# A change to a kernel

A Trainium2 kernel in Tile for eight cores. Each change is traced through the code before it is run; then its result is given, and at the end why.

## The inputs

From the reference program:

~~~python
kernel_name = 'mk_seq_preln_d1_jaxref_r4_3fe075'
~~~

The reference program's inputs, by name, type and shape, before any split over the cores:

~~~text
L0_attn_inputs: bfloat16 [16, 512, 256]
L0_attn_W_qkv: bfloat16 [256, 4096]
L0_attn_W_out: bfloat16 [2048, 256]
L0_ffn_U1: bfloat16 [256, 64]
L0_ffn_V1: bfloat16 [64, 1024]
L0_ffn_b1: bfloat16 [1024]
L0_ffn_U2: bfloat16 [1024, 64]
L0_ffn_V2: bfloat16 [64, 256]
L0_ffn_b2: bfloat16 [256]
~~~

## The kernel

This version passes the check below.

~~~python
import math
import numpy as np
import concourse.bass as bass
import concourse.tile as tile
from concourse import mybir
from concourse.libnrt import PhysicalAddress
from concourse.replica_groups import get_dma_mask_from_physical, logical_to_physical_core_id
FP = mybir.dt.float32
BF = mybir.dt.bfloat16
ACT = mybir.ActivationFunctionType
ALU = mybir.AluOpType
NB, S, D = 2, 512, 256
NH, NKV, HD = 32, 16, 64
NG = 8
EPS = 1e-5
def input_shard_spec():
    return {"L0_attn_inputs": (("core_a", "core_b", "hbm"), None, None)}
def _slopes():
    base = 2.0 ** (-(2.0 ** (-(math.log2(NH) - 3))))
    return (base ** np.arange(1, NH + 1, dtype=np.float32)).astype(np.float32)
def kernel(tc: tile.TileContext, ins: dict, outs: list) -> None:
    nc = tc.nc
    x_in = ins["L0_attn_inputs"]
    wqkv = ins["L0_attn_W_qkv"]
    wout = ins["L0_attn_W_out"]
    out = outs[0]
    slopes = _slopes()
    p = np.arange(128, dtype=np.float32)
    bias_np = np.zeros((128, NH * 4), np.float32)
    for h in range(NH):
        for d in range(4):
            bias_np[:, h * 4 + d] = slopes[h] * (p - 56.0 - 128.0 * d)
    bias_dr = nc.inline_tensor(bias_np, name="alibi_bias_tab")
    cst_dr = nc.inline_tensor(np.eye(128, dtype=np.float32), name="const_tab")
    from contextlib import ExitStack
    with ExitStack() as es:
        cpool = es.enter_context(tc.tile_pool(name="cpool", bufs=1))
        wpool = es.enter_context(tc.tile_pool(name="wpool", bufs=1))
        qkpool = es.enter_context(tc.tile_pool(name="qkpool", bufs=3))
        apool = es.enter_context(tc.tile_pool(name="apool", bufs=1))
        spool = es.enter_context(tc.tile_pool(name="spool", bufs=2))
        ppool = es.enter_context(tc.tile_pool(name="ppool", bufs=4))
        fpool = es.enter_context(tc.tile_pool(name="fpool", bufs=2))
        ps_sc = es.enter_context(tc.tile_pool(name="ps_sc", bufs=2, space=bass.MemoryType.PSUM))
        ps_r = es.enter_context(tc.tile_pool(name="ps_r", bufs=4, space=bass.MemoryType.PSUM))
        x_sb = cpool.tile([128, 8, D], BF, name="x_sb")
        for b in range(2):
            eng = (nc.sync, nc.scalar)[b]
            eng.dma_start(out=x_sb[:, b * 4 : b * 4 + 4, :], in_=x_in[b, :, :].rearrange("(t p) d -> p t d", p=128))
        ident = cpool.tile([128, 128], BF, name="ident")
        nc.gpsimd.dma_start(out=ident[:], in_=cst_dr[:, :])
        btab = cpool.tile([128, NH * 4], FP, name="btab")
        nc.gpsimd.dma_start(out=btab[:], in_=bias_dr[:, :])
        nhalf = cpool.tile([128, 8], FP, name="nhalf")
        nc.gpsimd.memset(nhalf[:], -0.5)
        wq = wpool.tile([128, 4, 2048], BF, name="wq", offset=0)
        wk = wpool.tile([128, 4, 1024], BF, name="wk", offset=16384)
        wv = wpool.tile([128, 4, 1024], BF, name="wv", offset=24576)
        def load_w(dst, n0, n1, c0, eng):
            for half in range(2):
                eng.dma_start(
                    out=dst[64 * half : 64 * half + 64, :, n0:n1],
                    in_=wqkv[:, c0 + n0 : c0 + n1].rearrange("(c p) n -> p c n", p=64),
                )
        load_w(wk, 0, 256, 2048, nc.scalar)
        load_w(wq, 0, 256, 0, nc.sync)
        load_w(wv, 0, 256, 3072, nc.scalar)
        load_w(wq, 256, 2048, 0, nc.sync)
        load_w(wk, 256, 1024, 2048, nc.sync)
        load_w(wv, 256, 1024, 3072, nc.sync)
        wo = cpool.tile([128, 24, D], BF, name="wo")
        for half in range(2):
            nc.sync.dma_start(
                out=wo[64 * half : 64 * half + 64, :, :], in_=wout[0 : 24 * HD, :].rearrange("(h p) n -> p h n", p=64)
            )
        wo2 = cpool.tile([128, 2, 2, D], BF, name="wo2")
        for gg in range(2):
            for s in range(2):
                r0 = (24 + 4 * gg + 2 * s) * HD
                nc.sync.dma_start(
                    out=wo2[64 * s : 64 * s + 64, gg, :, :], in_=wout[r0 : r0 + 2 * HD, :].rearrange("(r p) n -> p r n", p=64)
                )
        u1 = cpool.tile([128, 2, 64], BF, name="u1")
        nc.sync.dma_start(out=u1[:], in_=ins["L0_ffn_U1"][:, :].rearrange("(k p) r -> p k r", p=128))
        v1 = cpool.tile([65, 1024], BF, name="v1")
        nc.sync.dma_start(out=v1[0:64, :], in_=ins["L0_ffn_V1"][:, :])
        nc.sync.dma_start(out=v1[64:65, :], in_=ins["L0_ffn_b1"][:].rearrange("(o n) -> o n", o=1))
        u2 = cpool.tile([128, 8, 64], BF, name="u2")
        nc.sync.dma_start(out=u2[:], in_=ins["L0_ffn_U2"][:, :].rearrange("(f p) r -> p f r", p=128))
        v2 = cpool.tile([65, D], BF, name="v2")
        nc.sync.dma_start(out=v2[0:64, :], in_=ins["L0_ffn_V2"][:, :])
        nc.sync.dma_start(out=v2[64:65, :], in_=ins["L0_ffn_b2"][:].rearrange("(o n) -> o n", o=1))
        def ln(src, ntile, dst, tag):
            mv = spool.tile([128, ntile, 2], FP, name="mv_" + tag)
            for i in range(ntile):
                st = spool.tile([128, 6], FP, name="st_" + tag)
                nc.vector.bn_stats(out=st[:], in_=src(i))
                nc.vector.bn_aggr(out=mv[:, i, :], in_=st[:])
            rs = spool.tile([128, ntile], FP, name="rs_" + tag)
            ve = spool.tile([128, ntile], FP, name="ve_" + tag)
            nc.vector.tensor_scalar(out=ve[:], in0=mv[:, :, 1], scalar1=EPS, scalar2=None, op0=ALU.add)
            nc.gpsimd.tensor_tensor(out=rs[:], in0=ve[:], in1=nhalf[:, 0:ntile], op=ALU.pow)
            for i in range(ntile):
                nc.vector.tensor_scalar(
                    out=dst(i), in0=src(i), scalar1=mv[:, i, 0:1], scalar2=rs[:, i : i + 1],
                    op0=ALU.subtract, op1=ALU.mult,
                )
        xn = cpool.tile([128, 8, D], BF, name="xn")
        xnT = cpool.tile([128, 4, S], BF, name="xnT")
        pt1 = [ps_r.tile([128, 2, S], BF, name="pt%d" % i, tag="rot") for i in range(2)]
        for b in range(2):
            ln(lambda i: x_sb[:, b * 4 + i, :], 4, lambda i: xn[:, b * 4 + i, :], "ln1")
            lo, hi = 64 * b, 64 * b + 64
            for t in range(4):
                for c in range(4):
                    nc.tensor.transpose(
                        out=pt1[c // 2][lo:hi, c % 2, t * 128 : (t + 1) * 128],
                        in_=xn[:, b * 4 + t, c * 64 : c * 64 + 64], identity=ident,
                    )
        nc.vector.tensor_copy(out=xnT[:, 0:2, :], in_=pt1[0][:])
        nc.scalar.copy(out=xnT[:, 2:4, :], in_=pt1[1][:])
        qk, vt, wg = {}, {}, {}
        def reorder(g, lo_eng, hi_eng):
            t = qkpool.tile([128, 4, 3, 2, 64], BF, name="wg", tag="wg", bufs=2)
            wg[g] = t
            kv = wk[64:128, :, g * 128 : (g + 1) * 128].rearrange("p c (s n) -> p c s n", n=64)
            for s in range(2):
                hi_eng(out=t[64:128, :, 2, s, :], in_=kv[:, :, 1 - s, :])
            for s in range(2):
                w = wq[:, :, g * 256 + s * 128 : g * 256 + s * 128 + 128].rearrange("p c (r n) -> p c r n", n=64)
                lo_eng(out=t[0:64, :, 0:2, s, :], in_=w[0:64])
                hi_eng(out=t[64:128, :, 0:2, 1 - s, :], in_=w[64:128])
        def proj_qk(g, r):
            if g not in qk:
                qk[g] = qkpool.tile([128, 3, 2, S], BF, name="qk", tag="qk")
            pb = [ps_r.tile([128, S], FP, name="pqk%d" % i, tag="rot") for i in range(2)]
            def step(c0, c1):
                for c in range(c0, c1):
                    for hf in range(2):
                        lo, hi = 64 * hf, 64 * hf + 64
                        if r == 2 and hf == 0:
                            w = wk[lo:hi, c, g * 128 : (g + 1) * 128]
                        else:
                            w = wg[g][lo:hi, c, r, :, :].rearrange("p s n -> p (s n)")
                        nc.tensor.matmul(pb[hf][:], lhsT=w, rhs=xnT[lo:hi, c, :], start=(c == 0), stop=(c == 3))
            step(0, 2)
            yield
            step(2, 4)
            for hf in range(2):
                eng = nc.scalar.copy if g == 0 and hf == 1 and r != 1 else nc.vector.tensor_copy
                eng(out=qk[g][:, r, hf, :], in_=pb[hf][:])
            yield
        def proj_v(g):
            vt[g] = qkpool.tile([128, 2, 4, 2, 65], BF, name="vt", tag="vt", bufs=4)
            nc.gpsimd.memset(vt[g][:, :, :, :, 64:65], 1.0)
            pb = [ps_r.tile([128, 4, 128], FP, name="pv%d" % i, tag="rot") for i in range(2)]
            def step(t0, t1):
                for t in range(t0, t1):
                    for c in range(4):
                        for hf in range(2):
                            lo, hi = 64 * hf, 64 * hf + 64
                            nc.tensor.matmul(
                                pb[hf][:, t, :], lhsT=xnT[lo:hi, c, t * 128 : (t + 1) * 128],
                                rhs=wv[lo:hi, c, g * 128 : (g + 1) * 128], start=(c == 0), stop=(c == 3),
                            )
            step(0, 2)
            yield
            step(2, 4)
            for hf in range(2):
                nc.vector.tensor_copy(
                    out=vt[g][:, hf, :, :, 0:64], in_=pb[hf][:].rearrange("p t (a n) -> p t a n", n=64)
                )
            yield
        def proj(g):
            yield from proj_qk(g, 2)
            yield from proj_qk(g, 0)
            yield from proj_qk(g, 1)
            yield from proj_v(g)
        def layout(i0, i1):
            spans, idx, o = {}, {}, 0
            for d in range(4):
                js = [j for j in range(4) if i0 <= j + d < i1]
                spans[d] = (o, js)
                for j in js:
                    idx[(j, j + d)] = o
                    o += 1
            return spans, idx
        PIECES = {"full": (0, 4, ((0,), (1,), (2, 3))), "lo": (0, 2, ((0, 1),)), "hi": (2, 4, ((0, 2), (1, 3)))}
        def scores(pt, spec, piece):
            i0, i1, tiles = PIECES[piece]
            spans, _ = layout(i0, i1)
            same = spec[0][3] == spec[1][3]
            for dl in tiles:
                sc = ps_sc.tile([128, 2, S], FP, name="sc", tag="sc")
                off = 0
                parts = []
                for d in dl:
                    o, js = spans[d]
                    for k, j in enumerate(js):
                        for hf in range(2):
                            lo, hi = 64 * hf, 64 * hf + 64
                            g, r, sl, h = spec[hf]
                            nc.tensor.matmul(
                                sc[:, hf, off + k * 128 : off + (k + 1) * 128],
                                lhsT=qk[g][lo:hi, 2, sl, j * 128 : (j + 1) * 128],
                                rhs=qk[g][lo:hi, r, sl, (j + d) * 128 : (j + d + 1) * 128],
                                start=True, stop=True,
                            )
                    parts.append((d, off, o, len(js)))
                    off += len(js) * 128
                for d, po, o, n in parts:
                    for hs in ((slice(0, 2),) if same else (slice(0, 1), slice(1, 2))):
                        h = spec[hs.start][3]
                        nc.scalar.activation(
                            out=pt[:, hs, o : o + n, :],
                            in_=sc[:, hs, po : po + n * 128].rearrange("p s (j q) -> p s j q", q=128),
                            func=ACT.Exp, bias=btab[:, h * 4 + d : h * 4 + d + 1], scale=0.125,
                        )
                    if d == 0:
                        nc.gpsimd.affine_select(
                            out=pt[:, :, o : o + n, :], in_=pt[:, :, o : o + n, :], pattern=[[0, 2], [0, n], [1, 128]],
                            compare_op=ALU.is_ge, fill=0.0, base=0, channel_multiplier=-1,
                        )
                yield
        rl = cpool.tile([128, NH, 2, 4], FP, name="rl")
        def av(pt, s, g, hh, b, odst, piece):
            a = hh // 2
            h = 4 * g + hh
            i0, i1, _ = PIECES[piece]
            ni = i1 - i0
            _, idx = layout(i0, i1)
            u = ps_r.tile([128, ni, 65], FP, name="u", tag="rot")
            for i in range(i0, i1):
                for j in range(i + 1):
                    nc.tensor.matmul(
                        u[:, i - i0, :], lhsT=pt[:, s, idx[(j, i)], :], rhs=vt[g][:, b, j, a, :],
                        start=(j == 0), stop=(j == i),
                    )
            nc.vector.reciprocal(out=rl[:, h, b, i0:i1], in_=u[:, :, 64])
            nc.vector.tensor_tensor(
                out=odst, in0=u[:, :, 0:64], in1=rl[:, h, b, i0:i1].unsqueeze(2).broadcast_to([128, ni, 64]), op=ALU.mult
            )
        att = apool.tile([128, 24, S], BF, name="att")
        att2 = apool.tile([128, 2, 4, S], BF, name="att2")
        yacc = cpool.tile([128, 8, D], FP, name="yacc")
        def outproj_main(tp, k):
            i0 = [b * 4 + 2 * tp for b in range(2)]
            pb = [ps_r.tile([128, 2, D], FP, name="po%d" % i, tag="rot") for i in range(2)]
            for kk in range(2):
                t = 2 * tp + kk
                for h in range(24):
                    for b in range(2):
                        lo, hi = 64 * b, 64 * b + 64
                        nc.tensor.matmul(
                            pb[b][:, kk, :], lhsT=att[lo:hi, h, t * 128 : (t + 1) * 128], rhs=wo[lo:hi, h, :],
                            start=(h == 0), stop=(h == 23),
                        )
                    if h % 8 == 7 and not (kk == 1 and h == 23):
                        yield
            for b in range(2):
                nc.vector.tensor_tensor(
                    out=yacc[:, i0[b] : i0[b] + 2, :], in0=pb[b][:], in1=x_sb[:, i0[b] : i0[b] + 2, :], op=ALU.add
                )
            yield
        def run(gen, n=1):
            for _ in range(n):
                if next(gen, "end") == "end":
                    return
        def chain(gens):
            for x in gens:
                yield from x
        reorder(0, nc.gpsimd.tensor_copy, nc.scalar.copy)
        run(proj_qk(0, 2), 100)
        run(proj_qk(0, 0), 100)
        reorder(1, nc.gpsimd.tensor_copy, nc.gpsimd.tensor_copy)
        fills = chain([proj_qk(0, 1), proj_v(0)] + [proj(g) for g in range(1, NG)])
        nfill = 4 + 8 * (NG - 1)
        done = 0
        pts = {}
        osb = {}
        def av_main(n):
            g, hh = n // 4, n % 4
            if hh == 0:
                osb[g] = spool.tile([128, 4, 4, 2, 64], BF, name="osb", tag="osb")
            for b in range(2):
                av(pts[n], b ^ (hh // 2), g, hh, b, osb[g][:, hh, :, b, :], "full")
            if hh == 3:
                nc.sync.dma_start_transpose(
                    out=att[:, 4 * g : 4 * g + 4, :].rearrange("p h (i q) -> p (h i) q", q=128),
                    in_=osb[g][:].rearrange("p h i b d -> p (h i b d)"),
                )
        for n in range(24):
            g, hh = n // 4, n % 4
            if hh == 0 and g + 2 < NG:
                reorder(g + 2, nc.gpsimd.tensor_copy, nc.gpsimd.tensor_copy)
            a, r = hh // 2, hh % 2
            pts[n] = ppool.tile([128, 2, 10, 128], BF, name="P", tag="P")
            sc = scores(pts[n], [(g, r, a ^ hf, n) for hf in range(2)], "full")
            for k in range(2):
                run(sc)
                want = -(-(2 * n + k + 1) * nfill // 48)
                run(fills, want - done)
                done = want
            run(sc, 2)
            if n > 0:
                av_main(n - 1)
        TOK = {0: (0, 0, 4), 1: (1, 0, 2), 2: (1, 2, 4)}
        NAME = {0: "full", 1: "lo", 2: "hi"}
        def scores_tail(pc, q):
            b = TOK[pc][0]
            gg, r = q // 2, q % 2
            pts[(pc, q)] = ppool.tile([128, 2, 10, 128], BF, name="P", tag="P")
            return scores(
                pts[(pc, q)], [(6 + gg, r, b, 24 + 4 * gg + 2 * (hf ^ b) + r) for hf in range(2)], NAME[pc]
            )
        def av_tail(pc, q):
            b, i0, i1 = TOK[pc]
            ni = i1 - i0
            gg, r = q // 2, q % 2
            o2 = spool.tile([128, ni, 2, 64], BF, name="o2", tag="o2_%d" % ni)
            for s in range(2):
                av(pts[(pc, q)], s ^ b, 6 + gg, 2 * s + r, b, o2[:, :, s, :], NAME[pc])
            dst = att2[:, b, q, i0 * 128 : i1 * 128]
            if q < 3:
                nc.sync.dma_start_transpose(
                    out=dst.rearrange("p (i q) -> p i q", q=128), in_=o2[:].rearrange("p i s d -> p (i s d)")
                )
            else:
                pt = ps_r.tile([128, ni * 128], BF, name="pto", tag="rot")
                for i in range(ni):
                    nc.tensor.transpose(
                        out=pt[:, i * 128 : (i + 1) * 128], in_=o2[:, i, :, :].rearrange("p s d -> p (s d)"), identity=ident
                    )
                nc.vector.tensor_copy(out=dst, in_=pt[:])
        ysb = [fpool.tile([128, TOK[pc][2] - TOK[pc][1], D], BF, name="ysb%d" % pc, bufs=1) for pc in range(3)]
        pTs = {}
        def tail_a(pc):
            b, t0, t1 = TOK[pc]
            nt = t1 - t0
            xn2 = fpool.tile([128, nt, D], BF, name="xn2", tag="xn2_%d" % nt)
            for tp in range(nt // 2):
                po = ps_r.tile([128, 2, D], FP, name="po", tag="rot")
                for kk in range(2):
                    t = t0 + 2 * tp + kk
                    for q in range(4):
                        nc.tensor.matmul(
                            po[:, kk, :], lhsT=att2[:, b, q, t * 128 : (t + 1) * 128], rhs=wo2[:, q // 2, q % 2, :],
                            start=(q == 0), stop=(q == 3),
                        )
                i0 = b * 4 + t0 + 2 * tp
                nc.vector.tensor_tensor(out=yacc[:, i0 : i0 + 2, :], in0=po[:], in1=yacc[:, i0 : i0 + 2, :], op=ALU.add)
                ln(lambda i: yacc[:, i0 + i, :], 2, lambda i: xn2[:, 2 * tp + i, :], "ln2")
                yield
            xT = fpool.tile([128, 2, nt * 128], BF, name="xT", tag="xT%d" % nt)
            pt = ps_r.tile([128, 2, nt, 128], BF, name="pt2", tag="rot")
            for i in range(nt):
                for k in range(2):
                    nc.tensor.transpose(out=pt[:, k, i, :], in_=xn2[:, i, k * 128 : (k + 1) * 128], identity=ident)
            nc.vector.tensor_copy(out=xT[:], in_=pt[:].rearrange("p k i q -> p k (i q)"))
            yield
            pp = ps_r.tile([64, nt * 128], FP, name="pp", tag="rot")
            for k in range(2):
                nc.tensor.matmul(pp[:], lhsT=u1[:, k, :], rhs=xT[:, k, :], start=(k == 0), stop=(k == 1))
            nc.vector.tensor_copy(out=pTs[pc][0:64, :], in_=pp[:])
            yield
        for pc in range(3):
            nt = TOK[pc][2] - TOK[pc][1]
            pTs[pc] = fpool.tile([65, nt * 128], BF, name="pT%d" % pc, bufs=1)
            nc.gpsimd.memset(pTs[pc][64:65, :], 1.0)
        qTs = {}
        for pc in range(3):
            nt = TOK[pc][2] - TOK[pc][1]
            qTs[pc] = fpool.tile([65, nt * 128], BF, name="qT%d" % pc, bufs=1)
            nc.gpsimd.memset(qTs[pc][64:65, :], 1.0)
        def tail_b(pc):
            b, t0, t1 = TOK[pc]
            n = (t1 - t0) * 128
            nf = 1024 // n
            hT = fpool.tile([128, 8, n], BF, name="hT", tag="hT%d" % n, bufs=512 // n)
            for fp in range(8 // nf):
                hp = ps_sc.tile([128, nf, n], FP, name="hp", tag="sc")
                for q in range(nf):
                    f = nf * fp + q
                    nc.tensor.matmul(hp[:, q, :], lhsT=v1[:, f * 128 : (f + 1) * 128], rhs=pTs[pc][:], start=True, stop=True)
                nc.scalar.activation(out=hT[:, nf * fp : nf * fp + nf, :], in_=hp[:], func=ACT.Gelu_apprx_tanh)
                yield
            qp = ps_r.tile([64, n], FP, name="qp", tag="rot")
            for f in range(8):
                nc.tensor.matmul(qp[:], lhsT=u2[:, f, :], rhs=hT[:, f, :], start=(f == 0), stop=(f == 7))
            nc.vector.tensor_copy(out=qTs[pc][0:64, :], in_=qp[:])
            yield
            for tp in range((t1 - t0) // 2):
                yp = ps_r.tile([128, 2, D], FP, name="yp", tag="rot")
                for k in range(2):
                    i = 2 * tp + k
                    nc.tensor.matmul(yp[:, k, :], lhsT=qTs[pc][:, i * 128 : (i + 1) * 128], rhs=v2[:], start=True, stop=True)
                i0 = b * 4 + t0 + 2 * tp
                nc.vector.tensor_tensor(
                    out=ysb[pc][:, 2 * tp : 2 * tp + 2, :], in0=yp[:], in1=yacc[:, i0 : i0 + 2, :], op=ALU.add
                )
            yield
        om = chain(outproj_main(tp, 0) for tp in range(2))
        a0, a1, a2 = (tail_a(pc) for pc in range(3))
        b0, b1, b2 = (tail_b(pc) for pc in range(3))
        plan = {
            (0, 0): [[om], []], (0, 1): [[om], [om, om]], (0, 2): [[om], [om, om]], (0, 3): [[om], [om, om]],
            (1, 0): [[om]], (1, 1): [[om]], (1, 2): [[om]], (1, 3): [[]],
            (2, 0): [[a0], [a0]], (2, 1): [[a1], [a0]], (2, 2): [[a0], [a1]], (2, 3): [[a1], []],
        }
        prev = None
        for pc in range(3):
            for q in range(4):
                sc = scores_tail(pc, q)
                for grp in plan[(pc, q)]:
                    run(sc)
                    for x in grp:
                        run(x)
                run(sc, 4)
                if prev is None:
                    av_main(23)
                else:
                    av_tail(*prev)
                prev = (pc, q)
        run(b0, 2)
        av_tail(2, 3)
        for x in (a2, b0, b0, a2, b1, a2, b1, b2, b0, b2, b1, b0, b1):
            run(x)
        run(b2, 100)
        for x in (om, a0, a1, a2, b0, b1):
            run(x, 100)
        land = [
            wpool.tile([128, 8, TOK[pc][2] - TOK[pc][1], D], BF, name="land%d" % pc, offset=o * 16384 // 2)
            for pc, o in ((0, 0), (1, 2), (2, 3))
        ]
        with tc.collective(replica_groups=[list(range(8))], shared_outs=[x[:] for x in land], sems=3) as cc:
            for arm in tc.SwitchCoreId([mybir.EngineType.Pool, mybir.EngineType.SP], n=128):
                rank = arm.logical % 8
                root_phys = logical_to_physical_core_id(arm.logical - rank, arm.node_id_4)
                if rank == 0:
                    total = 0
                    cc.wait_entry_barrier(synchronizes=[x[:] for x in land])
                    for r in range(1, 8):
                        sp = logical_to_physical_core_id(arm.logical + r, arm.node_id_4)
                        total += bin(get_dma_mask_from_physical(sp, root_phys)).count("1")
                    for pc in range(3):
                        b, t0, t1 = TOK[pc]
                        def dst(r):
                            return out[2 * r + b, t0 * 128 : t1 * 128, :].rearrange("(t p) d -> p t d", p=128)
                        nc.sync.dma_start(out=dst(0), in_=ysb[pc][:])
                        cc.wait_inc(cc.sems[pc], total, acquire=[land[pc][:]])
                        for r in range(1, 8):
                            nc.sync.dma_start(out=dst(r), in_=land[pc][:, r])
                else:
                    pa = PhysicalAddress.from_phys(root_phys, node_id=arm.node_id_4)
                    for pc in range(3):
                        cc.remote_dma(
                            land[pc][:, rank].rearrange("p t d -> p (t d)"), ysb[pc][:].rearrange("p t d -> p (t d)"),
                            remote_sem=cc.sems[pc], pid=pa.pnc, routing_id=pa.rid,
                            dma_engine_mask=get_dma_mask_from_physical(arm.pa.phys, root_phys),
                        )
~~~

## The check

Each version is built for the chip and then run in the instruction-level simulator with its race detector on. The run must end, and the outputs must be finite and agree with the reference within bounds. A version can fail by a data race, a semaphore race, a deadlock, NaN or inf, wrong values, a read of memory that it has not written, or a refusal by the build. The simulator fills memory that was never written with NaN and refuses most reads of bytes that still belong to an earlier tile. Tile gives a tile its slot at its first write; tiles of one tag take their slots in the order in which the code first writes them, while other ready work may be reordered; a deadlock over slots is found when the kernel is built.

## Change 1, to the kernel above

~~~diff
--- before.py
+++ after.py
@@ -90,7 +90,7 @@
         v2 = cpool.tile([65, D], BF, name="v2")
         nc.sync.dma_start(out=v2[0:64, :], in_=ins["L0_ffn_V2"][:, :])
         nc.sync.dma_start(out=v2[64:65, :], in_=ins["L0_ffn_b2"][:].rearrange("(o n) -> o n", o=1))
-        def ln(src, ntile, dst, tag):
+        def ln_stats(src, ntile, tag):
             mv = spool.tile([128, ntile, 2], FP, name="mv_" + tag)
             for i in range(ntile):
                 st = spool.tile([128, 6], FP, name="st_" + tag)
@@ -100,11 +100,15 @@
             ve = spool.tile([128, ntile], FP, name="ve_" + tag)
             nc.vector.tensor_scalar(out=ve[:], in0=mv[:, :, 1], scalar1=EPS, scalar2=None, op0=ALU.add)
             nc.gpsimd.tensor_tensor(out=rs[:], in0=ve[:], in1=nhalf[:, 0:ntile], op=ALU.pow)
+            return mv, rs
+        def ln_apply(src, ntile, dst, mv, rs):
             for i in range(ntile):
                 nc.vector.tensor_scalar(
                     out=dst(i), in0=src(i), scalar1=mv[:, i, 0:1], scalar2=rs[:, i : i + 1],
                     op0=ALU.subtract, op1=ALU.mult,
                 )
+        def ln(src, ntile, dst, tag):
+            ln_apply(src, ntile, dst, *ln_stats(src, ntile, tag))
         xn = cpool.tile([128, 8, D], BF, name="xn")
         xnT = cpool.tile([128, 4, S], BF, name="xnT")
         pt1 = [ps_r.tile([128, 2, S], BF, name="pt%d" % i, tag="rot") for i in range(2)]
@@ -246,17 +250,17 @@
         def outproj_main(tp, k):
             i0 = [b * 4 + 2 * tp for b in range(2)]
             pb = [ps_r.tile([128, 2, D], FP, name="po%d" % i, tag="rot") for i in range(2)]
-            for kk in range(2):
+            for kk, h0, h1 in ((0, 0, 8), (0, 8, 16), (0, 16, 24), (1, 0, 8), (1, 8, 16), (1, 16, 24)):
                 t = 2 * tp + kk
-                for h in range(24):
+                for h in range(h0, h1):
                     for b in range(2):
                         lo, hi = 64 * b, 64 * b + 64
                         nc.tensor.matmul(
                             pb[b][:, kk, :], lhsT=att[lo:hi, h, t * 128 : (t + 1) * 128], rhs=wo[lo:hi, h, :],
                             start=(h == 0), stop=(h == 23),
                         )
-                    if h % 8 == 7 and not (kk == 1 and h == 23):
-                        yield
+                if (kk, h0) != (1, 16):
+                    yield
             for b in range(2):
                 nc.vector.tensor_tensor(
                     out=yacc[:, i0[b] : i0[b] + 2, :], in0=pb[b][:], in1=x_sb[:, i0[b] : i0[b] + 2, :], op=ALU.add
@@ -304,130 +308,149 @@
             run(sc, 2)
             if n > 0:
                 av_main(n - 1)
-        TOK = {0: (0, 0, 4), 1: (1, 0, 2), 2: (1, 2, 4)}
-        NAME = {0: "full", 1: "lo", 2: "hi"}
-        def scores_tail(pc, q):
-            b = TOK[pc][0]
-            gg, r = q // 2, q % 2
-            pts[(pc, q)] = ppool.tile([128, 2, 10, 128], BF, name="P", tag="P")
-            return scores(
-                pts[(pc, q)], [(6 + gg, r, b, 24 + 4 * gg + 2 * (hf ^ b) + r) for hf in range(2)], NAME[pc]
-            )
-        def av_tail(pc, q):
-            b, i0, i1 = TOK[pc]
-            ni = i1 - i0
-            gg, r = q // 2, q % 2
-            o2 = spool.tile([128, ni, 2, 64], BF, name="o2", tag="o2_%d" % ni)
-            for s in range(2):
-                av(pts[(pc, q)], s ^ b, 6 + gg, 2 * s + r, b, o2[:, :, s, :], NAME[pc])
-            dst = att2[:, b, q, i0 * 128 : i1 * 128]
-            if q < 3:
-                nc.sync.dma_start_transpose(
-                    out=dst.rearrange("p (i q) -> p i q", q=128), in_=o2[:].rearrange("p i s d -> p (i s d)")
-                )
-            else:
-                pt = ps_r.tile([128, ni * 128], BF, name="pto", tag="rot")
-                for i in range(ni):
-                    nc.tensor.transpose(
-                        out=pt[:, i * 128 : (i + 1) * 128], in_=o2[:, i, :, :].rearrange("p s d -> p (s d)"), identity=ident
+        E = mybir.EngineType
+        with tc.manual_schedule(engines={E.PE, E.Activation, E.DVE, E.Pool}):
+            TOK = {0: (0, 0, 4), 1: (1, 0, 2), 2: (1, 2, 4)}
+            NAME = {0: "full", 1: "lo", 2: "hi"}
+            def scores_tail(pc, q):
+                b = TOK[pc][0]
+                gg, r = q // 2, q % 2
+                pts[(pc, q)] = ppool.tile([128, 2, 10, 128], BF, name="P", tag="P")
+                return scores(
+                    pts[(pc, q)], [(6 + gg, r, b, 24 + 4 * gg + 2 * (hf ^ b) + r) for hf in range(2)], NAME[pc]
+                )
+            def av_tail(pc, q):
+                b, i0, i1 = TOK[pc]
+                ni = i1 - i0
+                gg, r = q // 2, q % 2
+                o2 = spool.tile([128, ni, 2, 64], BF, name="o2", tag="o2_%d" % ni, bufs=3)
+                for s in range(2):
+                    av(pts[(pc, q)], s ^ b, 6 + gg, 2 * s + r, b, o2[:, :, s, :], NAME[pc])
+                dst = att2[:, b, q, i0 * 128 : i1 * 128]
+                if q < 3:
+                    nc.sync.dma_start_transpose(
+                        out=dst.rearrange("p (i q) -> p i q", q=128), in_=o2[:].rearrange("p i s d -> p (i s d)")
                     )
-                nc.vector.tensor_copy(out=dst, in_=pt[:])
-        ysb = [fpool.tile([128, TOK[pc][2] - TOK[pc][1], D], BF, name="ysb%d" % pc, bufs=1) for pc in range(3)]
-        pTs = {}
-        def tail_a(pc):
-            b, t0, t1 = TOK[pc]
-            nt = t1 - t0
-            xn2 = fpool.tile([128, nt, D], BF, name="xn2", tag="xn2_%d" % nt)
-            for tp in range(nt // 2):
-                po = ps_r.tile([128, 2, D], FP, name="po", tag="rot")
-                for kk in range(2):
-                    t = t0 + 2 * tp + kk
-                    for q in range(4):
-                        nc.tensor.matmul(
-                            po[:, kk, :], lhsT=att2[:, b, q, t * 128 : (t + 1) * 128], rhs=wo2[:, q // 2, q % 2, :],
-                            start=(q == 0), stop=(q == 3),
-                        )
-                i0 = b * 4 + t0 + 2 * tp
-                nc.vector.tensor_tensor(out=yacc[:, i0 : i0 + 2, :], in0=po[:], in1=yacc[:, i0 : i0 + 2, :], op=ALU.add)
-                ln(lambda i: yacc[:, i0 + i, :], 2, lambda i: xn2[:, 2 * tp + i, :], "ln2")
+                else:
+                    pt = ps_r.tile([128, ni * 128], BF, name="pto", tag="rot")
+                    for i in range(ni):
+                        nc.tensor.transpose(
+                            out=pt[:, i * 128 : (i + 1) * 128], in_=o2[:, i, :, :].rearrange("p s d -> p (s d)"), identity=ident
+                        )
+                    nc.vector.tensor_copy(out=dst, in_=pt[:])
+            ysb = [fpool.tile([128, TOK[pc][2] - TOK[pc][1], D], BF, name="ysb%d" % pc, bufs=1) for pc in range(3)]
+            pTs = {}
+            def tail_a(pc):
+                b, t0, t1 = TOK[pc]
+                nt = t1 - t0
+                xn2 = fpool.tile([128, nt, D], BF, name="xn2", tag="xn2_%d" % nt)
+                stats = []
+                for tp in range(nt // 2):
+                    po = ps_r.tile([128, 2, D], FP, name="po", tag="rot")
+                    i0 = b * 4 + t0 + 2 * tp
+                    for kk in range(2):
+                        t = t0 + 2 * tp + kk
+                        for q in range(4):
+                            nc.tensor.matmul(
+                                po[:, kk, :], lhsT=att2[:, b, q, t * 128 : (t + 1) * 128], rhs=wo2[:, q // 2, q % 2, :],
+                                start=(q == 0), stop=(q == 3),
+                            )
+                    for kk in range(2):
+                        nc.vector.tensor_tensor(
+                            out=yacc[:, i0 + kk, :], in0=po[:, kk, :], in1=yacc[:, i0 + kk, :], op=ALU.add
+                        )
+                    stats.append(ln_stats(lambda i: yacc[:, i0 + i, :], 2, "ln2"))
+                    yield
+                for tp in range(nt // 2):
+                    i0 = b * 4 + t0 + 2 * tp
+                    ln_apply(lambda i: yacc[:, i0 + i, :], 2, lambda i: xn2[:, 2 * tp + i, :], *stats[tp])
                 yield
-            xT = fpool.tile([128, 2, nt * 128], BF, name="xT", tag="xT%d" % nt)
-            pt = ps_r.tile([128, 2, nt, 128], BF, name="pt2", tag="rot")
-            for i in range(nt):
+                xT = fpool.tile([128, 2, nt * 128], BF, name="xT", tag="xT%d" % nt)
+                pt = ps_r.tile([128, 2, nt, 128], BF, name="pt2", tag="rot")
+                for i in range(nt):
+                    for k in range(2):
+                        nc.tensor.transpose(out=pt[:, k, i, :], in_=xn2[:, i, k * 128 : (k + 1) * 128], identity=ident)
+                nc.vector.tensor_copy(out=xT[:], in_=pt[:].rearrange("p k i q -> p k (i q)"))
+                yield
+                pp = ps_r.tile([64, nt * 128], FP, name="pp", tag="rot")
                 for k in range(2):
-                    nc.tensor.transpose(out=pt[:, k, i, :], in_=xn2[:, i, k * 128 : (k + 1) * 128], identity=ident)
-            nc.vector.tensor_copy(out=xT[:], in_=pt[:].rearrange("p k i q -> p k (i q)"))
-            yield
-            pp = ps_r.tile([64, nt * 128], FP, name="pp", tag="rot")
-            for k in range(2):
-                nc.tensor.matmul(pp[:], lhsT=u1[:, k, :], rhs=xT[:, k, :], start=(k == 0), stop=(k == 1))
-            nc.vector.tensor_copy(out=pTs[pc][0:64, :], in_=pp[:])
-            yield
-        for pc in range(3):
-            nt = TOK[pc][2] - TOK[pc][1]
-            pTs[pc] = fpool.tile([65, nt * 128], BF, name="pT%d" % pc, bufs=1)
-            nc.gpsimd.memset(pTs[pc][64:65, :], 1.0)
-        qTs = {}
-        for pc in range(3):
-            nt = TOK[pc][2] - TOK[pc][1]
-            qTs[pc] = fpool.tile([65, nt * 128], BF, name="qT%d" % pc, bufs=1)
-            nc.gpsimd.memset(qTs[pc][64:65, :], 1.0)
-        def tail_b(pc):
-            b, t0, t1 = TOK[pc]
-            n = (t1 - t0) * 128
-            nf = 1024 // n
-            hT = fpool.tile([128, 8, n], BF, name="hT", tag="hT%d" % n, bufs=512 // n)
-            for fp in range(8 // nf):
-                hp = ps_sc.tile([128, nf, n], FP, name="hp", tag="sc")
-                for q in range(nf):
-                    f = nf * fp + q
-                    nc.tensor.matmul(hp[:, q, :], lhsT=v1[:, f * 128 : (f + 1) * 128], rhs=pTs[pc][:], start=True, stop=True)
-                nc.scalar.activation(out=hT[:, nf * fp : nf * fp + nf, :], in_=hp[:], func=ACT.Gelu_apprx_tanh)
+                    nc.tensor.matmul(pp[:], lhsT=u1[:, k, :], rhs=xT[:, k, :], start=(k == 0), stop=(k == 1))
+                nc.vector.tensor_copy(out=pTs[pc][0:64, :], in_=pp[:])
                 yield
-            qp = ps_r.tile([64, n], FP, name="qp", tag="rot")
-            for f in range(8):
-                nc.tensor.matmul(qp[:], lhsT=u2[:, f, :], rhs=hT[:, f, :], start=(f == 0), stop=(f == 7))
-            nc.vector.tensor_copy(out=qTs[pc][0:64, :], in_=qp[:])
-            yield
-            for tp in range((t1 - t0) // 2):
-                yp = ps_r.tile([128, 2, D], FP, name="yp", tag="rot")
-                for k in range(2):
-                    i = 2 * tp + k
-                    nc.tensor.matmul(yp[:, k, :], lhsT=qTs[pc][:, i * 128 : (i + 1) * 128], rhs=v2[:], start=True, stop=True)
-                i0 = b * 4 + t0 + 2 * tp
-                nc.vector.tensor_tensor(
-                    out=ysb[pc][:, 2 * tp : 2 * tp + 2, :], in0=yp[:], in1=yacc[:, i0 : i0 + 2, :], op=ALU.add
-                )
-            yield
-        om = chain(outproj_main(tp, 0) for tp in range(2))
-        a0, a1, a2 = (tail_a(pc) for pc in range(3))
-        b0, b1, b2 = (tail_b(pc) for pc in range(3))
-        plan = {
-            (0, 0): [[om], []], (0, 1): [[om], [om, om]], (0, 2): [[om], [om, om]], (0, 3): [[om], [om, om]],
-            (1, 0): [[om]], (1, 1): [[om]], (1, 2): [[om]], (1, 3): [[]],
-            (2, 0): [[a0], [a0]], (2, 1): [[a1], [a0]], (2, 2): [[a0], [a1]], (2, 3): [[a1], []],
-        }
-        prev = None
-        for pc in range(3):
-            for q in range(4):
-                sc = scores_tail(pc, q)
-                for grp in plan[(pc, q)]:
-                    run(sc)
-                    for x in grp:
+            for pc in range(3):
+                nt = TOK[pc][2] - TOK[pc][1]
+                pTs[pc] = fpool.tile([65, nt * 128], BF, name="pT%d" % pc, bufs=1)
+                nc.gpsimd.memset(pTs[pc][64:65, :], 1.0)
+            qTs = {}
+            for pc in range(3):
+                nt = TOK[pc][2] - TOK[pc][1]
+                qTs[pc] = fpool.tile([65, nt * 128], BF, name="qT%d" % pc, bufs=1)
+                nc.gpsimd.memset(qTs[pc][64:65, :], 1.0)
+            def tail_b(pc):
+                b, t0, t1 = TOK[pc]
+                n = (t1 - t0) * 128
+                nf = 1024 // n
+                hT = fpool.tile([128, 8, n], BF, name="hT", tag="hT%d" % n, bufs=512 // n)
+                qp = None
+                for fp in range(8 // nf + 1):
+                    if fp < 8 // nf:
+                        hp = ps_sc.tile([128, nf, n], FP, name="hp", tag="sc")
+                        for q in range(nf):
+                            f = nf * fp + q
+                            nc.tensor.matmul(
+                                hp[:, q, :], lhsT=v1[:, f * 128 : (f + 1) * 128], rhs=pTs[pc][:], start=True, stop=True
+                            )
+                        nc.scalar.activation(out=hT[:, nf * fp : nf * fp + nf, :], in_=hp[:], func=ACT.Gelu_apprx_tanh)
+                        yield
+                    if fp > 0:
+                        if qp is None:
+                            qp = ps_r.tile([64, n], FP, name="qp", tag="rot")
+                        for f in range(nf * (fp - 1), nf * fp):
+                            nc.tensor.matmul(qp[:], lhsT=u2[:, f, :], rhs=hT[:, f, :], start=(f == 0), stop=(f == 7))
+                        if fp == 8 // nf:
+                            nc.vector.tensor_copy(out=qTs[pc][0:64, :], in_=qp[:])
+                        yield
+                for tp in range((t1 - t0) // 2):
+                    yp = ps_r.tile([128, 2, D], FP, name="yp", tag="rot")
+                    for k in range(2):
+                        i = 2 * tp + k
+                        nc.tensor.matmul(yp[:, k, :], lhsT=qTs[pc][:, i * 128 : (i + 1) * 128], rhs=v2[:], start=True, stop=True)
+                    i0 = b * 4 + t0 + 2 * tp
+                    nc.vector.tensor_tensor(
+                        out=ysb[pc][:, 2 * tp : 2 * tp + 2, :], in0=yp[:], in1=yacc[:, i0 : i0 + 2, :], op=ALU.add
+                    )
+                yield
+            om = chain(outproj_main(tp, 0) for tp in range(2))
+            a0, a1, a2 = (tail_a(pc) for pc in range(3))
+            b0, b1, b2 = (tail_b(pc) for pc in range(3))
+            plan = {
+                (0, 0): ((om,), (om,), ()), (0, 1): ((), (om,), ()), (0, 2): ((om,), (om,), ()), (0, 3): ((om,), (om,), (om,)),
+                (1, 0): ((om,), ()), (1, 1): ((om,), (a0,)), (1, 2): ((om,), (a0,)), (1, 3): ((om,), (a0,)),
+                (2, 0): ((a0,), (a0,), ()), (2, 1): ((b0, a1), (b0,), (b0, b0)), (2, 2): ((a1,), (b0, b0, a1), (b0, b0)),
+                (2, 3): ((), (a1, b0), (b0,)),
+            }
+            prev = None
+            for pc in range(3):
+                for q in range(4):
+                    sc = scores_tail(pc, q)
+                    groups = plan[(pc, q)]
+                    for grp in groups[:-1]:
+                        run(sc)
+                        for x in grp:
+                            run(x)
+                    run(sc, 4)
+                    if prev is None:
+                        av_main(23)
+                    else:
+                        av_tail(*prev)
+                    for x in groups[-1]:
                         run(x)
-                run(sc, 4)
-                if prev is None:
-                    av_main(23)
-                else:
-                    av_tail(*prev)
-                prev = (pc, q)
-        run(b0, 2)
-        av_tail(2, 3)
-        for x in (a2, b0, b0, a2, b1, a2, b1, b2, b0, b2, b1, b0, b1):
-            run(x)
-        run(b2, 100)
-        for x in (om, a0, a1, a2, b0, b1):
-            run(x, 100)
+                    prev = (pc, q)
+            av_tail(2, 3)
+            for x in (b1, a2, b1, b1, a2, b1, a2, b1, a2, b2, b2, b2, b2, b2):
+                run(x)
+            for x in (om, a0, a1, a2, b0, b1, b2):
+                run(x, 100)
         land = [
             wpool.tile([128, 8, TOK[pc][2] - TOK[pc][1], D], BF, name="land%d" % pc, offset=o * 16384 // 2)
             for pc, o in ((0, 0), (1, 2), (2, 3))
~~~

### Trace

**Step 1. The hunks in order.**
- `ln` is split into `ln_stats` (returns `mv`, `rs`) and `ln_apply`. Tags `mv_ln2`, `rs_ln2`, `st_ln2` and `ve_ln2` keep two slots in `spool`.
- `outproj_main` runs six pieces `(kk, h0, h1)` in place of nested loops with a conditional yield. It touches two `rot` PSUM tiles and `yacc`.
- The tail is wrapped in `tc.manual_schedule` for PE, Activation, DVE and Pool.
- `o2` gets `bufs=3`.
- `tail_a` adds `yacc` per token tile, collects `stats`, and has an extra stage for `ln_apply`.
- `tail_b` interleaves the `u2` matmuls with the `v1` matmuls, so `qp` (tag `rot`) lives across yields.
- `plan` is rewritten: the last group of each entry runs after `av_main`/`av_tail`. The closing sequence changes too.

**Step 2. The ln split.** For `ln1`, `ln` calls `ln_stats` and then `ln_apply` with the same `src`, so the instructions come in the old order. `tail_a(0)` keeps two `(mv, rs)` pairs live, and two slots exist. A third pair, from `a1`, must wait until `a0` has applied its own. The lambdas in `ln_apply` are called at once, with `i0` and `tp` recomputed in the second loop. This closes, provided `a1` starts after `a0`'s third stage; step 5 counts that.

**Step 3. Stages of `om`.** The tuple list has six pieces. `if (kk, h0) != (1, 16): yield` gives five yields. The sixth call runs `(1, 16, 24)`, then the two adds `out=yacc[:, i0[b] : i0[b] + 2, :]`, then the final yield. So each `outproj_main` takes six calls, and `chain` makes twelve.
- Call 6 (tp=0, `i0 = [0, 4]`) writes `yacc` tiles 0, 1, 4, 5.
- Call 12 (tp=1, `i0 = [2, 6]`) writes `yacc` tiles 2, 3, 6, 7.

No other instruction writes `yacc` first: `tail_a` is the only other writer, and it also reads it as `in1`.

**Step 4. Does `om` read `att` before it is produced?** `att` heads 20 to 23 come from the transpose issued in `av_main(23)`, run at the end of (0,0). Calls 1 and 2, in (0,0), read h 0..7 and 8..15. Call 3 reads h 16..23, and it is in the second group of (0,1), after `av_main(23)`. That order is sound.

**Step 5. Counting `om` and `a0` through the new plan.** The loop runs `groups[:-1]`, then `av`, then `groups[-1]`.
- (0,0): `((om,), (om,), ())` brings `om` to 2.
- (0,1): `((), (om,), ())` brings it to 3.
- (0,2): `((om,), (om,), ())` brings it to 5.
- (0,3): `((om,), (om,), (om,))` brings it to 8; call 6 is in its first group.
- (1,0): `((om,), ())` brings it to 9.
- (1,1): `((om,), (a0,))` brings it to 10, then `a0` call 1.
- (1,2): `((om,), (a0,))` brings it to 11, then `a0` call 2.
- (1,3): `((om,), (a0,))` brings it to 12, then `a0` call 3.
- (2,0): `a0` calls 4 and 5.

`a1` begins in (2,1), so the condition of step 2 holds.

**Step 6. Does each `a0` stage find its `yacc`?** Call 1 has tp=0 and `i0 = 0`; tiles 0 and 1 were written by `om` call 6 in (0,3). It also reads `att2[:, 0, q]`, whose last part, q=3, comes from `av_tail(0, 3)` in (1,0). That is in order.

Call 2 has tp=1 and `i0 = b * 4 + t0 + 2 * tp = 2`. It issues `out=yacc[:, i0 + kk, :], in0=po[:, kk, :], in1=yacc[:, i0 + kk, :]` for tiles 2 and 3. At that point `om` has made 11 calls, and call 11 ended after piece `(1, 8, 16)` of tp=1. The add that writes tiles 2 and 3 is call 12, in (1,3), later in the code.

Could Tile move the writer ahead? Dependencies follow trace order, so the later `om` add becomes a write after the `a0` access. DVE's order is also pinned by `manual_schedule(engines={E.PE, E.Activation, E.DVE, E.Pool})`. Nothing brings call 12 forward.

**Step 7. Checking the count against the old plan.** The old plan had `om` calls 1, 3, 3, 3, 1, 1, a sum of 12 by (1,1), with `a0` starting in (2,0). There every `yacc` tile existed before `tail_a`. The new plan reaches 12 only in (1,3), while `a0` call 2 sits in (1,2). The discrepancy is real, one call short.

**Step 8. What follows.** `yacc` is a `cpool` tile with `bufs=1`; tiles 2 and 3 have no earlier write and no earlier owner under that tag. The add reads bytes never written, which the simulator holds as NaN. `ln_stats` for tp=1 then takes statistics from that sum. Later call 12 overwrites tiles 2 and 3 with finite data, which also loses the `wo2` contribution. The NaN `mv` and `rs` would still reach `xn2` in call 3.

**Step 9. Could a slot deadlock in the build come first?** `rot` has four slots. `om` holds two across yields, leaving two for `u`, `pto` and `a0`'s `po`, each freed by a DVE read traced right behind it. `qp` of `b0` opens at its third call, in (2,1), after `om` is finished, and is one slot. `b1`'s `qp` opens in the closing sequence; `b0`'s `qp` was copied out by call 8, in (2,2). `sc` has two slots, used by score tiles and `hp`, each read by ScalarE in traced order. `hT512` has one slot and one user; `hT256` has two for `b1` and `b2`. `P` has four slots with about two live. No cycle appears.

**Step 10. The rest, briefly.** `pTs[0]` is written at `a0` call 5 in (2,0), before `b0` starts in (2,1). `a1` reads `att2[:, 1, q, 0:256]`, complete after `av_tail(1, 3)` in (2,0). `qp` accumulates over f 0..7 with `start=(f == 0)`, and its bank belongs to that tile alone, so the zero-region rule of the Trainium skill's PSUM page is not breached. `o2` with a third slot adds 1024 + 512 bytes per partition, which is small. The body of `manual_schedule` itself is not printed.

**Step 11. Weighing.** One fault is certain on every schedule: `a0`'s second stage reads `yacc[:, 2:4]` before `om`'s twelfth call writes it. Its first manifestation is a read of never-written memory; NaN statistics and the lost attention contribution come after it. The forecast is a failure by that unwritten read.

Verdict before the run: it reads memory that it has not written, or goes out of bounds (chance of passing: 4 in 100).

### Result

The version read memory that it had not written, or went out of bounds.

~~~text
concourse.bass_interp.WorkerFailure: Worker process crashed during simulation: 1 (exit code 1), 2 (exit code 1), 3 (exit code 1), 4 (exit code 1), 5 (exit code 1), 6 (exit code 1), 7 (exit code 1), 8 (exit code 1)
Worker 1 raised RuntimeError: Attempt to read data for sbuf tensor yacc_246 (id: 38) accessed memory that's uninitialized
(The other workers' errors are in this exception's `raised`, and on stderr.)
~~~

## Trying a fix

Step 6 found this fault: `yacc_246` is `yacc`, and `a0`'s second call, in (1, 2), reads tiles 2 and 3 before `om`'s twelfth call, in (1, 3). A repair must move that call ahead, which the plan row can do.

~~~diff
--- before.py
+++ after.py
@@ -426,5 +426,5 @@
             plan = {
                 (0, 0): ((om,), (om,), ()), (0, 1): ((), (om,), ()), (0, 2): ((om,), (om,), ()), (0, 3): ((om,), (om,), (om,)),
-                (1, 0): ((om,), ()), (1, 1): ((om,), (a0,)), (1, 2): ((om,), (a0,)), (1, 3): ((om,), (a0,)),
+                (1, 0): ((om,), ()), (1, 1): ((om,), (a0,)), (1, 2): ((om, om), (a0,)), (1, 3): ((), (a0,)),
                 (2, 0): ((a0,), (a0,), ()), (2, 1): ((b0, a1), (b0,), (b0, b0)), (2, 2): ((a1,), (b0, b0, a1), (b0, b0)),
                 (2, 3): ((), (a1, b0), (b0,)),
~~~

`om` now makes calls 11 and 12 in the first group of (1, 2), so every `yacc` tile is written before `a0`'s second call in the last group. The total stays twelve, and `om`'s two `rot` tiles are released earlier. `a1` and `a2` start later with their `yacc` and `att2` parts written. What remains is a fault beyond the unwritten read, in the pinned order or the interleaved `qp`; the counts show none. Chance of passing: 90 in 100.

The patched version passed the check.

The pass confirms that call 12 ahead of `a0`'s second call cures the unwritten read; the patched version was not run on a chip. In the code the twelfth call now also stands ahead of `av_tail(1, 1)` and of the scores of (1, 3), which the fault did not require. The try said that a repair must move that call ahead, which is stricter than the rule: calling `a0`'s second stage only after call 12, with its later stages and their users moved to match, would also meet it. It gives up `om`'s filler between the score stage and `av_tail` in (1, 3). The empty first group of `(0, 1): ((), (om,), ())` could take the extra call instead, untested. The pass does not test the other hunks alone.

## Why change 1 failed

The deciding rule comes from the code and the message: a tile that a VectorE `tensor_tensor` takes as an input, as `yacc` here, may be read only after the bytes read have been written through that tile, and here the order of the generator calls decides that. Before the change, the plan had made all twelve `om` calls by (1, 1) and started `a0` only in (2, 0).

A chip would be harmed too: LayerNorm would take stale bytes, and call 12 would then overwrite the `wo2` contribution.

The trace in hindsight. Steps 5 and 6 decided it and hold, and step 7's recount of the old plan confirms them.

Step 6 leaned partly on `manual_schedule`, whose body is not printed; the write after read in traced order alone carries the point. Step 9's slot argument was only sketched ("about two live"), but the failure came during simulation, so the build found no slot deadlock.

Step 8's NaN path was not reached, since the simulator refused the read. The loss of the `wo2` contribution has the same cause, and the patched version keeps that contribution. The pass shows no fault in the places that steps 2, 4 and 10 closed.

To carry over. When a change reschedules generators through a plan table, count the calls each producer needs before every tile is written, and check each consumer stage's call against that count by tile index, not only its first stage.
